# A change to a kernel

A Trainium2 kernel in Tile for eight cores. Each change is traced through the code before it is run; then its result is given, and at the end why.

## The inputs

From the reference program:

~~~python
kernel_name = 'mk_metaformer_d1_conv_nhwc96_887088'
~~~

The reference program's inputs, by name, type and shape, before any split over the cores:

~~~text
x: bfloat16 [2, 384, 384, 96]
L0_conv_Wr: bfloat16 [96, 6]
L0_conv_Wqkv: bfloat16 [6, 96, 48]
L0_conv_Wo: bfloat16 [6, 16, 96]
L0_conv_projW: bfloat16 [96, 96]
L0_conv_projb: bfloat16 [96]
L0_ffn_W1: bfloat16 [384, 96]
L0_ffn_b1: bfloat16 [384]
L0_ffn_W2: bfloat16 [96, 384]
L0_ffn_b2: bfloat16 [96]
~~~

## The kernel

This version passes the check below.

~~~python
import math
import concourse.bass as bass
from concourse import mybir
from concourse.libnrt import TRN2_NUM_CORES_PER_NODE, PhysicalAddress, get_dma_mask_from_physical, logical_to_physical_core_id
from concourse.kernels.custom_comms.operand import DstId, remote_transfer
dt = mybir.dt
BF, F32, F16, I16 = dt.bfloat16, dt.float32, dt.float16, dt.int16
A = mybir.AluOpType
AF = mybir.ActivationFunctionType
AX = mybir.AxisListType
PSUM = bass.MemoryType.PSUM
DRAM = bass.MemoryType.DRAM
C = 96
NH = 6
HD = 16
KS = 64
BW = 6
NT = 2 * BW
GB = 3
GW = GB * BW
ROWS = GW * NH
BIG = 3.0e38
MAGIC = 1.5 * 2.0 ** 31
def input_shard_spec():
    return {"x": ("core_a", ("core_b", "hbm"), None, None)}
def quant_e5m2(nc, ap16):
    nc.vector.tensor_scalar(ap16.bitcast(I16), ap16.bitcast(I16), MAGIC, MAGIC, A.add, A.subtract)
class Op:
    __slots__ = ("name", "prio", "opts", "fn", "after", "uses", "psum", "frees", "lat", "eng", "end", "left", "outs")
class Plan:
    CROSS, SAME = 0.2, 0.11
    def __init__(self, nbufs, banks, start, weight, window):
        self.ops, self.nbufs, self.nbanks = {}, nbufs, banks
        self.free = dict(start)
        self.users = {}
        self.readers = {}
        self.weight, self.window = weight, window
    def add(self, name, prio, opts, fn, after=(), uses=(), psum=0, frees=(), lat=0.0):
        op = Op()
        op.name, op.prio, op.fn, op.psum, op.lat = name, prio, fn, psum, lat
        op.opts = opts if isinstance(opts, list) else [opts]
        op.after, op.uses, op.frees = list(after), list(uses), list(frees)
        op.end, op.outs = None, []
        assert name not in self.ops, name
        self.ops[name] = op
        for u in op.uses:
            self.users.setdefault(u, []).append(op)
        for f in op.frees:
            self.readers.setdefault(f, []).append(op)
    def run(self, tick=None):
        ops, free = self.ops, self.free
        for op in ops.values():
            deps = [ops[a] for a in op.after]
            for tag, i in op.uses:
                deps += self.users.get((tag, i - self.nbufs[tag]), [])
            op.after = deps
            op.left = len(deps)
            for q in deps:
                q.outs.append(op)
        ready = [op for op in ops.values() if op.left == 0]
        bank_free = [0.0] * self.nbanks
        held = {}
        waiting = sorted(ops.values(), key=lambda q: q.prio)
        lo = 0
        count = len(ops)
        while count:
            while waiting[lo].end is not None:
                lo += 1
            limit = waiting[lo].prio + self.window
            avail = sorted(t for t in bank_free if t is not None)
            best = None
            hungry = None
            for op in ready:
                if op.psum and op.prio <= limit and (hungry is None or op.prio < hungry.prio):
                    hungry = op
            for op in ready:
                if op.prio > limit and op is not waiting[lo]:
                    continue
                tb = 0.0
                if op.psum:
                    need = op.psum if op is hungry else op.psum + hungry.psum
                    if need > len(avail):
                        if op.psum > len(avail) or op is not hungry:
                            continue
                    tb = avail[need - 1]
                pick = None
                for k, (eng, dur, *bias) in enumerate(op.opts):
                    t = max(free[eng], tb)
                    for q in op.after:
                        t = max(t, q.end + q.lat + (self.SAME if q.eng == eng else self.CROSS))
                    c = t + dur + (bias[0] if bias else 0.0)
                    if pick is None or c < pick[0]:
                        pick = (c, t, eng, dur)
                score = pick[1] + self.weight * op.prio
                if best is None or score < best[0]:
                    best = (score, op, pick)
            assert best is not None, [(q.name, q.psum) for q in ready][:20]
            _, op, (_, t, eng, dur) = best
            ready.remove(op)
            op.eng, op.end = eng, t + dur
            free[eng] = op.end if eng != "PE" else t + dur
            count -= 1
            if op.psum:
                order = sorted((q, i) for i, q in enumerate(bank_free) if q is not None)[:op.psum]
                banks = [i for _, i in order]
                for n, i in enumerate(banks):
                    bank_free[i] = None
                    key = (op.name, n)
                    held[key] = [i, len(self.readers[key]), 0.0]
                op.fn(eng, banks)
            else:
                op.fn(eng)
            for f in op.frees:
                h = held[f]
                h[1] -= 1
                h[2] = max(h[2], op.end + self.CROSS)
                if h[1] == 0:
                    bank_free[h[0]] = h[2]
            for q in op.outs:
                q.left -= 1
                if q.left == 0:
                    ready.append(q)
            if tick:
                tick(op, t)
def build(tc, ins, comm, n_batches=24):
    nc = tc.nc
    x = ins["x"]
    import contextlib
    with contextlib.ExitStack() as es:
        pool = lambda name, bufs, **kw: es.enter_context(tc.tile_pool(name=name, bufs=bufs, **kw))
        const = pool("const", 1)
        setup = pool("setup", 1)
        ps = pool("ps", 1, space=PSUM)
        dram = pool("dram", 1, space=DRAM)
        work = pool("work", 1)
        made = {}
        NBUF = dict(xt=6, xT=11, xq=1, st=2, nrm=2, lg=2, la=2, L=2, m8=2, mask=1, pos=2, posT=2, xr=2, S0=2, S1=2, Xg=2, qk=2,
                    vb=2, el=2, posb=3, mx=2, mT=2, E=2, den=2, ob=2, at=3, s2=2, ss=2, n16=2, a1=4, qT=2, hq=2, z=2, s1=2, obuf=2)
        def T(tag, i, shape, dtype, key=None, p=None):
            k = (tag, i) if key is None else (key, i)
            if k not in made:
                made[k] = (p or work).tile(shape, dtype, name=f"{key or tag}{i % NBUF[tag]}")
            return made[k]
        def bank(i, shape, dtype=F32):
            return ps.tile(shape, dtype, tag=f"x{i}", bufs=1, name=f"pst{i}")
        def copy(eng, out, in_):
            if eng == "ACT":
                nc.scalar.activation(out, in_, AF.Copy)
            elif eng == "DVE":
                nc.vector.tensor_copy(out, in_)
            else:
                nc.gpsimd.tensor_copy(out, in_)
        identf = const.tile([128, 128], F32, name="identf")
        nc.vector.memset(identf[:], 1.0)
        nc.gpsimd.affine_select(out=identf[:], in_=identf[:], pattern=[[-1, 128]], base=0,
                                channel_multiplier=1, compare_op=A.is_equal, fill=0.0)
        identb = const.tile([128, 128], BF, name="identb")
        nc.vector.tensor_copy(identb[:], identf[:])
        def load(b, nb, queues, part=range(16)):
            i, j0 = divmod(b, 4)
            j0 *= BW
            xt = T("xt", b // 2, [128, 2 * NT, C], BF)
            xv = xt[:].rearrange("p (w c) f -> p w c f", c=2)
            w0 = b % 2 * BW
            for q in part:
                c, r = divmod(q, 8)
                queues[r % len(queues)].dma_start(
                    out=xv[r * 16:(r + 1) * 16, w0:w0 + nb * BW, c, :],
                    in_=x[0, 16 * i + 8 * c + r, j0 * 16:(j0 + nb * BW) * 16, :].rearrange("(w k) f -> k w f", k=16))
        wqkv = setup.tile([C, NH, 3 * HD], BF, name="wqkv")
        nc.scalar.dma_start(out=wqkv[:], in_=ins["L0_conv_Wqkv"][:, :, :].rearrange("e i j -> i e j"))
        wr = setup.tile([C, NH], BF, name="wr")
        nc.sync.dma_start(out=wr[:], in_=ins["L0_conv_Wr"][:, :])
        load(0, 1, (nc.sync, nc.scalar))
        nc.scalar.preload_act_table_set("natural_log_exp_and_others")
        load(1, 1, (nc.sync, nc.scalar))
        onesb = const.tile([C, 1], BF, name="onesb")
        nc.vector.memset(onesb[:], 1.0)
        eps1 = const.tile([128, 1], F32, name="eps1")
        nc.vector.memset(eps1[:], 1e-6)
        eps2 = const.tile([128, 1], F32, name="eps2")
        nc.vector.memset(eps2[:], 1e-5)
        ln34 = const.tile([128, 1], F32, name="ln34")
        nc.vector.memset(ln34[:], math.log(4.0 / 3.0))
        ones_r = const.tile([128, 256], F32, name="ones_r")
        nc.vector.memset(ones_r[:], 1.0)
        cmat = const.tile([C, C], F32, name="cmat")
        nc.vector.tensor_scalar(cmat[:], identf[0:C, 0:C], -1.0 / C, None, A.add)
        cmat34 = const.tile([C, C], BF, name="cmat34")
        nc.vector.tensor_scalar(cmat34[:], identf[0:C, 0:C], 0.75, -0.75 / C, A.mult, A.add)
        identh = const.tile([128, 128], F16, name="identh")
        nc.vector.tensor_copy(identh[:], identf[:])
        negib = const.tile([128, 128], BF, name="negib")
        nc.vector.tensor_scalar(negib[:], identf[:], -1.0, None, A.mult)
        iota_s = const.tile([128, KS, BW * NH], BF, name="iota_s")
        nc.gpsimd.iota(iota_s[:], [[1, KS], [0, BW * NH]], base=1, channel_multiplier=0,
                       allow_small_or_imprecise_dtypes=True)
        slot = const.tile([128, 1], F32, name="slot")
        for hf in range(2):
            nc.gpsimd.iota(slot[hf * 64:(hf + 1) * 64, :], [[0, 1]], base=1, channel_multiplier=1,
                           allow_small_or_imprecise_dtypes=True)
        NP = BW * 3
        mts = [const.tile([C, 128], BF, name=f"mts{i}") for i in range(2)]
        obs = [const.tile([128, NP, 32], BF, name=f"obs{i}") for i in range(2)]
        vbs = [const.tile([128, NP, HD + 1], BF, name=f"vbs{i}") for i in range(2)]
        ats = [const.tile([C + 1, 512], BF, name=f"ats{i}") for i in range(3)]
        mxs = [const.tile([128, 32], BF, name=f"mxs{i}") for i in range(2)]
        for t in mts + obs + mxs:
            nc.gpsimd.memset(t[:], 0.0)
        for t in vbs:
            nc.gpsimd.memset(t[:, :, HD:HD + 1], 1.0)
        for t in ats:
            nc.gpsimd.memset(t[C:C + 1, :], 1.0)
        negsel = const.tile([C, NP, 64], BF, name="negsel")
        for p in range(3):
            nc.gpsimd.tensor_copy(negsel[p * 32:(p + 1) * 32], negib[p * 32:(p + 1) * 32, p * 32:p * 32 + NP].unsqueeze(2).broadcast_to([32, NP, 64]))
        wo = setup.tile([C, C], BF, name="wo")
        pw = setup.tile([C, C], BF, name="pw")
        w1 = setup.tile([128, 3, C], BF, name="w1")
        b1 = setup.tile([128, 3], BF, name="b1")
        w2 = setup.tile([C, 3 * 128], BF, name="w2")
        pb = setup.tile([C + 1, C], BF, name="pb")
        b2 = setup.tile([C + 1, C], BF, name="b2")
        def load_weights(eng):
            for p in range(3):
                for hf in range(2):
                    nc.sync.dma_start(out=wo[p * 32 + hf * HD:p * 32 + (hf + 1) * HD, :], in_=ins["L0_conv_Wo"][p + 3 * hf, :, :])
            nc.sync.dma_start(out=pw[:], in_=ins["L0_conv_projW"][:, :])
            nc.sync.dma_start(out=pb[C:C + 1, :], in_=ins["L0_conv_projb"][:].unsqueeze(0))
            nc.sync.dma_start(out=b2[C:C + 1, :], in_=ins["L0_ffn_b2"][:].unsqueeze(0))
            nc.sync.dma_start(out=w1[:], in_=ins["L0_ffn_W1"][:, :].rearrange("(j p) c -> p j c", p=128))
            nc.sync.dma_start(out=b1[:], in_=ins["L0_ffn_b1"][:].rearrange("(j p) -> p j", p=128))
            nc.sync.dma_start(out=w2[:], in_=ins["L0_ffn_W2"][:, :])
        wcat = setup.tile([C, NH * 48 + NH], F32, name="wcat")
        nc.vector.tensor_copy(wcat[:, 0:288], wqkv[:].rearrange("p e j -> p (e j)"))
        nc.vector.tensor_copy(wcat[:, 288:294], wr[:])
        pc = bank(7, [C, 294])
        nc.tensor.matmul(pc[:], lhsT=cmat[:], rhs=wcat[:], start=True, stop=True)
        wc = setup.tile([C, 294], F32, name="wc")
        nc.vector.tensor_copy(wc[:], pc[:])
        wcv = wc[:, 0:288].rearrange("p (e j) -> p e j", e=NH)
        wst = const.tile([C, 13], BF, name="wst")
        nc.vector.memset(wst[:, 12:13], 1.0)
        nc.vector.tensor_copy(wst[:, 0:6], wc[:, 288:294])
        nc.vector.tensor_tensor(wst[:, 6:12], wc[:, 288:294], wst[:, 0:6], A.subtract)
        wv = const.tile([C, NH, HD + 1], BF, name="wv")
        wqk = const.tile([C, NH, 2, 32], BF, name="wqk")
        def setup_qkv(eng):
            nc.vector.tensor_copy(wv[:, :, 0:HD], wcv[:, :, 32:48])
            nc.vector.tensor_copy(wv[:, :, HD:HD + 1], wc[:, 288:294].unsqueeze(2))
            nc.vector.memset(wqk[:], 0.0)
            nc.vector.tensor_scalar(wqk[:, :, 0, 0:HD], wcv[:, :, 0:16], 0.25, None, A.mult)
            nc.vector.tensor_copy(wqk[:, :, 1, 0:HD], wcv[:, :, 16:32])
        wop = const.tile([C + 1, C], BF, name="wop")
        wopc = const.tile([C + 1, C], BF, name="wopc")
        w1t = const.tile([C, 3, 128], F16, name="w1t")
        w2t = const.tile([128, 3, C], F16, name="w2t")
        b1f = const.tile([128, 3], F32, name="b1f")
        def setup_out(eng, banks):
            pt = bank(banks[0], [C, 2, C], BF)
            nc.tensor.transpose(pt[:, 0, :], wo[:], identb[0:C, 0:C])
            nc.tensor.transpose(pt[:, 1, :], pw[:], identb[0:C, 0:C])
            wot = setup.tile([C, 2, C], BF, name="wot")
            nc.vector.tensor_copy(wot[:], pt[:])
            pp = bank(banks[1], [C, C])
            nc.tensor.matmul(pp[:], lhsT=wot[:, 0, :], rhs=wot[:, 1, :], start=True, stop=True)
            wop32 = setup.tile([C + 1, C], F32, name="wop32")
            nc.vector.tensor_copy(wop32[0:C, :], pp[:])
            nc.vector.tensor_copy(wop32[C:C + 1, :], pb[C:C + 1, :])
            wsum = setup.tile([C + 1, 1], F32, name="wsum")
            nc.vector.tensor_reduce(wsum[:], wop32[:], AX.X, A.add)
            b2h = setup.tile([C + 1, C], F16, name="b2h")
            nc.vector.tensor_copy(b2h[C:C + 1, :], b2[C:C + 1, :])
            quant_e5m2(nc, b2h[C:C + 1, :])
            nc.vector.tensor_copy(wop[0:C, :], wop32[0:C, :])
            nc.vector.tensor_tensor(wop[C:C + 1, :], wop32[C:C + 1, :], b2h[C:C + 1, :], A.add)
            nc.vector.tensor_scalar(wsum[:], wsum[:], 1.0 / C, 0.75, A.mult, A.mult)
            nc.vector.tensor_scalar(wopc[:], wop32[:], 0.75, wsum[:], A.mult, A.subtract)
        def setup_ffn(eng, banks):
            w1h = setup.tile([128, 3, C], F16, name="w1h")
            nc.vector.tensor_copy(w1h[:], w1[:])
            quant_e5m2(nc, w1h[:])
            pw1 = bank(banks[0], [C, 3, 128], F16)
            for j in range(3):
                nc.tensor.transpose(pw1[:, j, :], w1h[:, j, :], identh[:])
            nc.scalar.activation(w1t[:], pw1[:], AF.Copy)
            w2h = setup.tile([C, 3 * 128], F16, name="w2h")
            nc.vector.tensor_copy(w2h[:], w2[:])
            quant_e5m2(nc, w2h[:])
            pw2 = bank(banks[1], [128, 3, C], F16)
            for j in range(3):
                nc.tensor.transpose(pw2[:, j, :], w2h[:, j * 128:(j + 1) * 128], identh[0:C, 0:C])
            nc.scalar.activation(w2t[:], pw2[:], AF.Copy)
            b1h = setup.tile([128, 4], F16, name="b1h")
            nc.vector.memset(b1h[:], 0.0)
            nc.vector.tensor_copy(b1h[:, 0:3], b1[:])
            quant_e5m2(nc, b1h[:])
            nc.vector.tensor_copy(b1f[:], b1h[:, 0:3])
        n_units = n_batches * 3
        sizes = [1, 2] + [GB] * ((n_batches - 3) // GB)
        n_groups = len(sizes)
        first = [sum(sizes[:g]) for g in range(n_groups)]
        group_of = [g for g in range(n_groups) for _ in range(sizes[g])]
        place = [i for g in range(n_groups) for i in range(sizes[g])]
        ready = [3 * (f - 3) for f in first]
        begin = [ready[group_of[b]] - 7 - (sizes[group_of[b]] - 1) + place[b] for b in range(n_batches)]
        bat = [dict() for _ in range(n_batches)]
        grp = [dict() for _ in range(n_groups)]
        unit = [dict() for _ in range(n_units)]
        plan = Plan(NBUF, 8, dict(PE=9.0, ACT=9.0, DVE=9.0, POOL=9.0, SP=9.0), 0.08, 9.0)
        add = plan.add
        nop = lambda *a: None
        add(("load", 0), begin[0], ("SP", 0.0), nop)
        add(("load", 1), begin[0], ("SP", 0.0), nop, lat=3.0)
        add(("weights",), begin[0], ("SP", 7.3), load_weights, lat=2.5)
        add(("setup_qkv",), begin[0] + 3, ("DVE", 0.7), setup_qkv)
        add(("setup_out",), begin[0] + 6, ("DVE", 3.0), setup_out, after=[("weights",)], psum=2)
        add(("setup_ffn",), begin[0] + 7, ("DVE", 2.0), setup_ffn, after=[("weights",), ("setup_out",)], psum=2)
        for nm in ("setup_out", "setup_ffn"):
            add((nm, "done"), begin[0] + 7, ("DVE", 0.0), nop, after=[(nm,)], frees=[((nm,), 0), ((nm,), 1)])
        def gt(g, tag, shape, dtype, key=None):
            t = T(tag, g, shape(GB), dtype, key)
            return t[tuple(slice(0, d) for d in shape(sizes[g]))]
        def stage_a(b):
            d, g, bi, p0 = bat[b], group_of[b], place[b], begin[b]
            gd = grp[g]
            ld = [("load", b)] if b < 2 else [("load", b - b % 2, q) for q in range(4)]
            xt = lambda: T("xt", b // 2, [128, 2 * NT, C], BF)[:, b % 2 * NT:(b % 2 + 1) * NT, :]
            d["xt"] = xt
            if b >= 2 and b % 2 == 0:
                for q in range(4):
                    add(("load", b, q), min(begin[b:b + 2]) - 6 + q * .5, ("SP", 2.3), lambda e, q=q: load(b, 2, (nc.sync,), range(4 * q, 4 * q + 4)),
                        uses=[("xt", b // 2)], lat=2.5)
            xT = d["xT"] = lambda: T("xT", b, [C, NT * 128], BF)
            xq = lambda: T("xq", b, [C, NT * 128], BF)
            for half in range(2):
                def tr(e, bk, half=half):
                    pt = d["pt", half] = bank(bk[0], [C, 6, 128], BF)
                    for t in range(6):
                        nc.tensor.transpose(pt[:, t, :], xt()[:, half * 6 + t, :], identb[:])
                def ev(e, half=half):
                    copy(e, xT()[:, half * 768:(half + 1) * 768], d["pt", half][:].rearrange("p a b -> p (a b)"))
                add(("tr", b, half), p0 + .2 + .4 * half, ("PE", .36), tr, after=ld, uses=[("xt", b // 2)], psum=1)
                add(("xT", b, half), p0 + .3 + .4 * half, [("DVE", .47), ("ACT", .69)], ev, after=[("tr", b, half)], uses=[("xT", b)],
                    frees=[(("tr", b, half), 0)])
            def sq(e):
                if e == "ACT":
                    nc.scalar.activation(xq()[:], xT()[:], AF.Square)
                else:
                    nc.gpsimd.tensor_tensor(xq()[:], xT()[:], xT()[:], A.mult)
            add(("xq", b), p0 + .7, [("POOL", 3.04, -1.0), ("ACT", 1.39)], sq, after=[("xT", b, 0), ("xT", b, 1)], uses=[("xq", b), ("xT", b)])
            def stats(e, bk):
                pst = d["pst"] = bank(bk[0], [128, NT, 14])
                for t in range(NT):
                    sl = slice(t * 128, (t + 1) * 128)
                    nc.tensor.matmul(pst[:, t, 0:13], lhsT=xT()[:, sl], rhs=wst[:], start=True, stop=True)
                    nc.tensor.matmul(pst[:, t, 13:14], lhsT=xq()[:, sl], rhs=onesb[:], start=True, stop=True)
            add(("stats", b), p0 + 1.8, ("PE", .8), stats, after=[("xq", b)], uses=[("xq", b), ("xT", b)], psum=1)
            add(("st", b), p0 + 1.9, [("ACT", .19), ("DVE", .24)],
                lambda e: copy(e, gt(g, "st", lambda n: [128, n * NT, 14], F32)[:, bi * NT:(bi + 1) * NT, :], d["pst"][:]),
                after=[("stats", b)], uses=[("st", g)], frees=[(("stats", b), 0)])
        def stage_k(g):
            gd, n, p0 = grp[g], sizes[g], ready[g] - 9
            rows = n * BW * NH
            st = lambda: gt(g, "st", lambda n: [128, n * NT, 14], F32)
            sq = lambda: gt(g, "nrm", lambda n: [128, n * NT], F32, "sq")
            var = lambda: gt(g, "nrm", lambda n: [128, n * NT], F32, "var")
            rs = gd["rs"] = lambda: gt(g, "nrm", lambda n: [128, n * NT], F32, "rs")
            lg = lambda: gt(g, "lg", lambda n: [128, n * NT, NH], F32)
            la = lambda: gt(g, "la", lambda n: [128, 2, n * BW, NH], F32)
            L = lambda: gt(g, "L", lambda n: [n * BW * NH, 256], F32)
            m8 = lambda: gt(g, "m8", lambda n: [n * BW * NH, 8], F32)
            mask = lambda: gt(g, "mask", lambda n: [n * BW * NH, 256], F32)
            cum = lambda: gt(g, "mask", lambda n: [n * BW * NH, 256], F32, "cum")
            pos = lambda: gt(g, "pos", lambda n: [n * BW * NH, 256], BF)
            posT = gd["posT"] = lambda: gt(g, "posT", lambda n: [128, 2, n * BW * NH], BF)
            posd = gd["posd"] = lambda: T("pos", g, [ROWS, 256], BF, "posd", dram)
            stats = [("st", b) for b in range(first[g], first[g] + n)]
            add(("nsq", g), p0 + 4.1, ("DVE", .09), lambda e: nc.vector.tensor_scalar(sq(), st()[:, :, 12], 1.0 / C, None, A.mult),
                after=stats, uses=[("nrm", g), ("st", g)])
            add(("nsq2", g), p0 + 4.1, ("DVE", .11), lambda e: nc.vector.tensor_tensor(sq(), sq(), sq(), A.mult), after=[("nsq", g)], uses=[("nrm", g)])
            add(("nvar", g), p0 + 4.1, ("DVE", .11), lambda e: nc.vector.scalar_tensor_tensor(var(), st()[:, :, 13], 1.0 / C, sq(), A.mult, A.subtract),
                after=[("nsq2", g)], uses=[("nrm", g), ("st", g)])
            add(("nmax", g), p0 + 4.1, ("DVE", .09), lambda e: nc.vector.tensor_scalar(var(), var(), 0.0, None, A.max), after=[("nvar", g)], uses=[("nrm", g)])
            add(("nln", g), p0 + 4.15, ("ACT", .22), lambda e: nc.scalar.activation(var(), var(), AF.Ln, bias=eps1[:]), after=[("nmax", g)], uses=[("nrm", g)])
            add(("nexp", g), p0 + 4.15, ("ACT", .12), lambda e: nc.scalar.activation(rs(), var(), AF.Exp, scale=-0.5), after=[("nln", g)], uses=[("nrm", g)])
            add(("lg", g), p0 + 4.2, ("DVE", .08 + .07 * n), lambda e: nc.vector.tensor_tensor(lg(), st()[:, :, 0:6], st()[:, :, 6:12], A.add),
                after=stats, uses=[("lg", g), ("st", g)])
            add(("la", g), p0 + 4.3, ("DVE", .08 + .07 * n), lambda e: nc.vector.tensor_tensor(
                la().rearrange("p c w h -> p w c h"), lg().rearrange("p (w c) h -> p w c h", c=2),
                rs().rearrange("p (w c) -> p w c", c=2).unsqueeze(3).broadcast_to([128, n * BW, 2, NH]), A.mult),
                after=[("lg", g), ("nexp", g)], uses=[("lg", g), ("la", g), ("nrm", g)])
            def lt(e, bk):
                pl = gd["pl"] = bank(bk[0], [rows, 256])
                for c in range(2):
                    nc.tensor.transpose(pl[:, c * 128:(c + 1) * 128], la()[:, c, :, :].rearrange("p w h -> p (w h)"), identf[:])
            add(("lt", g), p0 + 4.3, ("PE", .43), lt, after=[("la", g)], uses=[("la", g)], psum=1)
            add(("L", g), p0 + 4.4, [("ACT", .26), ("DVE", .33)], lambda e: copy(e, L(), gd["pl"][:]), after=[("lt", g)], uses=[("L", g)], frees=[(("lt", g), 0)])
            add(("mr", g, -1), p0 + 4.5, ("DVE", .01), lambda e: nc.vector.memset(L()[:, 0:1], BIG), after=[("L", g)], uses=[("L", g)])
            for r in range(8):
                at = p0 + 4.6 + .4 * r
                add(("m8", g, r), at, ("DVE", .34), lambda e: nc.vector.max(m8(), L()), after=[("mr", g, r - 1)], uses=[("L", g), ("m8", g)])
                add(("mr", g, r), at + .1, ("DVE", .34), lambda e: nc.vector.match_replace(L(), m8(), L(), -BIG), after=[("m8", g, r)], uses=[("L", g), ("m8", g)])
            add(("mask", g), p0 + 8.2, ("DVE", .2), lambda e: nc.vector.tensor_scalar(mask(), L(), -0.9 * BIG, None, A.is_le),
                after=[("mr", g, 7)], uses=[("L", g), ("mask", g)])
            add(("cum", g), p0 + 8.3, ("DVE", .58), lambda e: nc.vector.tensor_tensor_scan(cum(), ones_r[0:rows, :], mask(), 0.0, A.mult, A.add),
                after=[("mask", g)], uses=[("mask", g)])
            add(("pos", g), p0 + 8.4, ("DVE", .34), lambda e: nc.vector.tensor_tensor(pos(), cum(), mask(), A.mult), after=[("cum", g)], uses=[("mask", g), ("pos", g)])
            add(("posd", g), p0 + 8.5, ("SP", .57), lambda e: nc.sync.dma_start(out=posd()[0:rows], in_=pos()), after=[("pos", g)], uses=[("pos", g)], lat=2.0)
            def pt(e, bk):
                pp = gd["pp"] = bank(bk[0], [128, 2, 128], BF)
                for c in range(2):
                    nc.tensor.transpose(pp[:, c, 0:rows], pos()[:, c * 128:(c + 1) * 128], identb[0:rows, 0:rows])
            add(("pt", g), p0 + 9.1, ("PE", .1), pt, after=[("pos", g)], uses=[("pos", g)], psum=1)
            add(("posT", g), p0 + 9.15, [("DVE", .18), ("ACT", .24)], lambda e: copy(e, posT(), gd["pp"][:, :, 0:rows]), after=[("pt", g)], uses=[("posT", g)],
                frees=[(("pt", g), 0)])
        def stage_g(b):
            d, g, bi, p0 = bat[b], group_of[b], place[b], 3 * b
            gd = grp[g]
            xt = d["xt"]
            xr = lambda: T("xr", b, [128, NT, C], BF)
            S = lambda c: T(f"S{c}", b, [128, KS, BW * NH], BF)
            Xg = lambda: T("Xg", b, [C, NH, BW, KS], BF)
            qk = d["qk"] = lambda: T("qk", b, [C, 2, 2, BW, KS], BF)
            vb = d["vb"] = vbs[b % 2]
            el = d["el"] = lambda: T("el", b, [128, NP], F32)
            posb = d["ST"] = lambda: T("posb", b, [128, BW, 3, 256], BF)
            add(("xr", b), p0 - 8, ("POOL", 2.06), lambda e: nc.gpsimd.tensor_tensor(
                xr()[:], xt(), gd["rs"]()[:, bi * NT:(bi + 1) * NT].unsqueeze(2).broadcast_to([128, NT, C]), A.mult),
                after=[("nexp", g)], uses=[("xr", b), ("nrm", g), ("xt", b // 2)])
            for c in range(2):
                for part in range(2):
                    def sel(e, c=c, part=part):
                        sl = slice(part * 32, part * 32 + 32)
                        nc.vector.tensor_tensor(S(c)[:, sl, :], iota_s[:, sl, :],
                                                gd["posT"]()[:, c, bi * 36:(bi + 1) * 36].unsqueeze(1).broadcast_to([128, 32, 36]), A.is_equal)
                    add(("sel", b, c, part), p0 - 7.6 + c + .2 * part, ("DVE", .67), sel, after=[("posT", g)], uses=[(f"S{c}", b), ("posT", g)])
            for w in range(BW):
                def gather(e, bk, w=w):
                    px = d["pg", w] = bank(bk[0], [C, KS, NH])
                    for c in range(2):
                        nc.tensor.matmul(px[:], lhsT=xr()[:, 2 * w + c, :], rhs=S(c)[:, :, w * NH:(w + 1) * NH], start=c == 0, stop=c == 1)
                at = p0 - 6 + w // 2 + .12 + .34 * (w % 2)
                add(("ga", b, w), at, ("PE", .34), gather, after=[("xr", b)] + [("sel", b, c, q) for c in range(2) for q in range(2)],
                    uses=[("xr", b), ("S0", b), ("S1", b)], psum=1)
                add(("Xg", b, w), at + .08, [("ACT", .37), ("DVE", .46)],
                    lambda e, w=w: copy(e, Xg()[:, :, w, :], d["pg", w][:].rearrange("p s h -> p h s")),
                    after=[("ga", b, w)], uses=[("Xg", b)], frees=[(("ga", b, w), 0)])
            allg = [("Xg", b, w) for w in range(BW)]
            for k in range(2):
                for hf in range(2):
                    def proj(e, bk, k=k, hf=hf):
                        pz = d["pz", k, hf] = bank(bk[0], [C, BW * KS])
                        for p in range(3):
                            nc.tensor.matmul(pz[p * 32:(p + 1) * 32, :], lhsT=wqk[:, p + 3 * hf, k, :], rhs=Xg()[:, p + 3 * hf, :, :], start=True, stop=True)
                    at = p0 - 3 + 2 * k
                    add(("pj", b, k, hf), at, ("PE", .2), proj, after=allg + [("setup_qkv",)], uses=[("Xg", b)], psum=1)
                    add(("qk", b, k, hf), at + .1 + .2 * hf, [("ACT", .37), ("DVE", .46)],
                        lambda e, k=k, hf=hf: copy(e, qk()[:, k, hf, :, :].rearrange("p w s -> p (w s)"), d["pz", k, hf][:]),
                        after=[("pj", b, k, hf)], uses=[("qk", b)], frees=[(("pj", b, k, hf), 0)])
            def value(e, bk):
                pV = d["pV"] = bank(bk[0], [128, NP, HD + 1])
                for w in range(BW):
                    for p in range(3):
                        for hf in range(2):
                            h = p + 3 * hf
                            nc.tensor.matmul(pV[hf * 64:(hf + 1) * 64, w * 3 + p, :], lhsT=Xg()[:, h, w, :], rhs=wv[:, h, :], start=True, stop=True)
            add(("va", b), p0 - 2, ("PE", .57), value, after=allg + [("setup_qkv",)], uses=[("Xg", b)], psum=1)
            add(("vb", b), p0 - 1.8, [("DVE", .36), ("ACT", .31)], lambda e: copy(e, vb[:, :, 0:HD], d["pV"][:, :, 0:HD]), after=[("va", b)], uses=[("vb", b)],
                frees=[(("va", b), 0)])
            add(("el", b), p0 - 1.8, ("ACT", .07), lambda e: nc.scalar.activation(el()[:], d["pV"][:, :, HD], AF.Exp, scale=-1.0), after=[("va", b)], uses=[("el", b)],
                frees=[(("va", b), 0)])
            def pd(e):
                pv = gd["posd"]()[:].rearrange("(w h p) t -> h w p t", p=3, h=2)
                for hf in range(2):
                    nc.sync.dma_start(out=posb()[hf * 64:(hf + 1) * 64],
                                      in_=pv[hf, bi * BW:(bi + 1) * BW].rearrange("w p t -> w (p t)").partition_broadcast(64))
            add(("posb", b), p0 - 3, ("SP", 3.3), pd, after=[("posd", g)], uses=[("posb", b), ("pos", g)], lat=8.0)
            for u in range(3):
                def sc(e, u=u):
                    v = posb()[:, u * 2:(u + 1) * 2]
                    nc.vector.tensor_scalar(v, v, slot[:], None, A.is_equal)
                add(("ST", b, u), p0 + 1 + u * .3, ("DVE", .53), sc, after=[("posb", b)], uses=[("posb", b)])
        def stage_s(b):
            d, p0 = bat[b], 3 * b
            qk, el, vb = d["qk"], d["el"], d["vb"]
            mx, mT, ob = mxs[b % 2], mts[b % 2], obs[b % 2]
            d["ob"] = ob
            E = lambda: T("E", b, [128, 3, BW, KS], BF)
            den = lambda: T("den", b, [128, NP], F32)
            def smax(e, bk):
                p1 = d["p1"] = [bank(i, [128, 512]) for i in bk]
                for w in range(BW):
                    for p in range(3):
                        for hf in range(2):
                            nc.tensor.matmul(p1[p][hf * 64:(hf + 1) * 64, w * KS:(w + 1) * KS], lhsT=qk()[p * 32:(p + 1) * 32, 0, hf, w, :],
                                             rhs=qk()[p * 32:(p + 1) * 32, 1, hf, w, :], start=True, stop=True)
            add(("s1", b), p0, ("PE", .35), smax, after=[("qk", b, k, hf) for k in range(2) for hf in range(2)], uses=[("qk", b)], psum=3)
            for p in range(3):
                def smax2(e, p=p):
                    nc.vector.tensor_reduce(mx[:, 0:NP].rearrange("q (w p) -> q p w", p=3)[:, p, :],
                                            d["p1"][p][:, 0:BW * KS].rearrange("q (w k) -> q w k", k=KS), AX.X, A.max)
                add(("mx", b, p), p0 + .1 + .06 * p, ("DVE", .47), smax2, after=[("s1", b)], uses=[("mx", b)], frees=[(("s1", b), p)])
            def maxT(e, bk):
                pm = d["pm"] = bank(bk[0], [C, 128], BF)
                for p in range(3):
                    nc.tensor.transpose(pm[p * 32:(p + 1) * 32, :], mx[:], identb[:])
            add(("mt", b), p0 + .6, ("PE", .16), maxT, after=[("mx", b, p) for p in range(3)], uses=[("mx", b)], psum=1)
            add(("mT", b), p0 + .65, [("DVE", .13), ("ACT", .16)], lambda e: copy(e, mT[:], d["pm"][:]), after=[("mt", b)], uses=[("mT", b)], frees=[(("mt", b), 0)])
            def sexp(e, bk):
                p2 = d["p2"] = [bank(i, [128, 512]) for i in bk]
                for w in range(BW):
                    for p in range(3):
                        rows = slice(p * 32, (p + 1) * 32)
                        for hf in range(2):
                            dst = p2[p][hf * 64:(hf + 1) * 64, w * KS:(w + 1) * KS]
                            nc.tensor.matmul(dst, lhsT=qk()[rows, 1, hf, w, :], rhs=qk()[rows, 0, hf, w, :], start=True, stop=False)
                            nc.tensor.matmul(dst, lhsT=negsel[rows, w * 3 + p, :], rhs=mT[rows, hf * 64:(hf + 1) * 64],
                                             start=False, stop=True)
            add(("s2", b), p0 + 1, ("PE", .75), sexp, after=[("mT", b)], uses=[("qk", b), ("mT", b)], psum=3)
            for p in range(3):
                add(("E", b, p), p0 + 1.16 + .2 * p, ("ACT", .37),
                    lambda e, p=p: nc.scalar.activation(E()[:, p].rearrange("q w k -> q (w k)"), d["p2"][p][:, 0:BW * KS], AF.Exp),
                    after=[("s2", b)], uses=[("E", b)], frees=[(("s2", b), p)])
            def sout(e, bk):
                pO = d["pO"] = [bank(i, [128, 512]) for i in bk]
                for w in range(BW):
                    for p in range(3):
                        i = w * 3 + p
                        for hf in range(2):
                            sl = slice(hf * 64, hf * 64 + 64)
                            nc.tensor.matmul(pO[hf][sl, i * 17:i * 17 + 17], lhsT=E()[sl, p, w, :], rhs=vb[sl, i, :], start=True, stop=True)
            add(("so", b), p0 + 2, ("PE", .55), sout, after=[("E", b, p) for p in range(3)] + [("vb", b)], uses=[("E", b), ("vb", b)], psum=2)
            for hf in range(2):
                sl = slice(hf * 64, hf * 64 + 64)
                pO = lambda hf=hf, sl=sl: d["pO"][hf][sl, 0:NP * 17].rearrange("q (i j) -> q i j", j=17)
                add(("den", b, hf), p0 + 2.2, ("DVE", .09), lambda e, sl=sl, pO=pO: nc.vector.scalar_tensor_tensor(
                    den()[sl], el()[sl], 1.0, pO()[:, :, HD], A.add, A.mult), after=[("so", b), ("el", b)], uses=[("den", b), ("el", b)])
                add(("ob", b, hf), p0 + 2.3, ("DVE", .37), lambda e, hf=hf, sl=sl, pO=pO: nc.vector.tensor_tensor(
                    ob[sl, :, hf * HD:(hf + 1) * HD], pO()[:, :, 0:HD], den()[sl].unsqueeze(2).broadcast_to([64, NP, HD]), A.mult),
                    after=[("rcp", b)], uses=[("den", b), ("ob", b)], frees=[(("so", b), hf)])
            add(("rcp", b), p0 + 2.25, ("DVE", .18), lambda e: nc.vector.reciprocal(den()[:], den()[:]), after=[("den", b, 0), ("den", b, 1)], uses=[("den", b)])
        def stage_u(v):
            b, u = divmod(v, 3)
            d, ud, t0, p0 = bat[b], unit[v], u * 4, v + 3
            at = ats[v % 3]
            xT, xt, ob = d["xT"], d["xt"], d["ob"]
            s2 = lambda: T("s2", v, [128, 4, C], F32)
            ss = lambda: T("ss", v, [128, 4], F32)
            r2 = lambda: T("ss", v, [128, 4], F32, "r2")
            n16 = lambda: T("n16", v, [128, 4, C], F16)
            a1 = lambda: T("a1", v, [128, 4, C], BF)
            qT = lambda: T("qT", v, [C, 512], F16)
            hq = lambda: T("hq", v, [128, 3, 512], F16)
            z = lambda: T("z", v, [128, 4, C], F16)
            s1 = lambda: T("s1", v, [128, 4, C], F32)
            obuf = lambda: T("obuf", b // 2, [128, 2 * NT, C], BF)[:, (b % 2) * NT + t0:(b % 2) * NT + t0 + 4, :]
            def sct(e, bk):
                pA = ud["pA"] = bank(bk[0], [C, 2, 256])
                for wi in range(2):
                    for p in range(3):
                        nc.tensor.matmul(pA[p * 32:(p + 1) * 32, wi, :], lhsT=ob[:, (u * 2 + wi) * 3 + p, :], rhs=d["ST"]()[:, u * 2 + wi, p, :],
                                         start=True, stop=True)
            add(("sct", v), p0, ("PE", .32), sct, after=[("ob", b, 0), ("ob", b, 1), ("ST", b, u)], uses=[("ob", b), ("posb", b)], psum=1)
            add(("at", v), p0 + .06, [("ACT", .48), ("DVE", .6)], lambda e: copy(e, at[0:C, :], ud["pA"][:].rearrange("p a b -> p (a b)")),
                after=[("sct", v)], uses=[("at", v)], frees=[(("sct", v), 0)])
            def cen(e, bk):
                px = ud["px"] = bank(bk[0], [128, 4, C])
                for t in range(4):
                    nc.tensor.matmul(px[:, t, :], lhsT=xT()[:, (t0 + t) * 128:(t0 + t + 1) * 128], rhs=cmat34[:], start=True, stop=False)
                    nc.tensor.matmul(px[:, t, :], lhsT=at[:, t * 128:(t + 1) * 128], rhs=wopc[:], start=False, stop=True)
            add(("px", v), p0 + .3, ("PE", .35), cen, after=[("at", v), ("setup_out", "done")], uses=[("at", v), ("xT", b)], psum=1)
            add(("s2_", v), p0 + .36, ("ACT", .37), lambda e: nc.scalar.activation(s2()[:], ud["px"][:], AF.Square), after=[("px", v)], uses=[("s2", v)])
            add(("ss", v), p0 + .5, ("DVE", .47), lambda e: nc.vector.tensor_reduce(ss()[:], s2()[:], AX.X, A.add), after=[("s2_", v)], uses=[("s2", v), ("ss", v)])
            add(("ln", v), p0 + .62, ("ACT", .19), lambda e: nc.scalar.activation(ss()[:], ss()[:], AF.Ln, bias=eps2[:], scale=16.0 / 9.0 / C),
                after=[("ss", v)], uses=[("ss", v)])
            add(("r2", v), p0 + .62, ("ACT", .19), lambda e: nc.scalar.activation(r2()[:], ss()[:], AF.Exp, scale=-0.5, bias=ln34[:]), after=[("ln", v)], uses=[("ss", v)])
            add(("n16", v), p0 + .78, ("DVE", .47), lambda e: nc.vector.tensor_tensor(
                n16()[:], ud["px"][:], r2()[:].unsqueeze(2).broadcast_to([128, 4, C]), A.mult), after=[("r2", v)], uses=[("ss", v), ("n16", v)], frees=[(("px", v), 0)])
            add(("n16q", v), p0 + .8, ("DVE", .17), lambda e: quant_e5m2(nc, n16()[:]), after=[("n16", v)], uses=[("n16", v)])
            def res(e, bk):
                pa = ud["pa"] = bank(bk[0], [128, 4, C])
                for t in range(4):
                    nc.tensor.matmul(pa[:, t, :], lhsT=at[:, t * 128:(t + 1) * 128], rhs=wop[:], start=True, stop=True)
            add(("pa", v), p0 + .56, ("PE", .18), res, after=[("at", v), ("setup_out", "done")], uses=[("at", v)], psum=1)
            add(("a1", v), p0 + .7, [("ACT", .37), ("DVE", .46)], lambda e: copy(e, a1()[:], ud["pa"][:]), after=[("pa", v)], uses=[("a1", v)], frees=[(("pa", v), 0)])
            def utr(e, bk):
                pq = ud["pq"] = bank(bk[0], [C, 4, 128], F16)
                for t in range(4):
                    nc.tensor.transpose(pq[:, t, :], n16()[:, t, :], identh[:])
            add(("pq", v), p0 + 1.08, ("PE", .22), utr, after=[("n16q", v)], uses=[("n16", v)], psum=1)
            add(("qT", v), p0 + 1.14, [("DVE", .33), ("ACT", .48)], lambda e: copy(e, qT()[:], ud["pq"][:].rearrange("p a b -> p (a b)")),
                after=[("pq", v)], uses=[("qT", v)], frees=[(("pq", v), 0)])
            for j in range(3):
                def hid(e, bk, j=j):
                    ph = ud["ph", j] = bank(bk[0], [128, 512])
                    nc.tensor.matmul(ph[:], lhsT=w1t[:, j, :], rhs=qT()[:], start=True, stop=True)
                def relu(e, j=j):
                    if e == "ACT":
                        nc.scalar.activation(hq()[:, j, :], ud["ph", j][:], AF.Relu, bias=b1f[:, j:j + 1])
                    else:
                        nc.vector.tensor_scalar(hq()[:, j, :], ud["ph", j][:], b1f[:, j:j + 1], 0.0, A.add, A.max)
                add(("ph", v, j), p0 + 1.24 + .14 * j, ("PE", .22), hid, after=[("qT", v), ("setup_ffn", "done")], uses=[("qT", v)], psum=1)
                add(("hq", v, j), p0 + 1.3 + .14 * j, [("ACT", .57), ("DVE", .66)], relu, after=[("ph", v, j)], uses=[("hq", v)], frees=[(("ph", v, j), 0)])
            add(("hqq", v), p0 + 1.7, ("DVE", .47), lambda e: quant_e5m2(nc, hq()[:]), after=[("hq", v, j) for j in range(3)], uses=[("hq", v)])
            def out(e, bk):
                py = ud["py"] = bank(bk[0], [128, 4, C])
                for t in range(4):
                    for j in range(3):
                        nc.tensor.matmul(py[:, t, :], lhsT=hq()[:, j, t * 128:(t + 1) * 128], rhs=w2t[:, j, :], start=j == 0, stop=j == 2)
            add(("py", v), p0 + 2.06, ("PE", .52), out, after=[("hqq", v)], uses=[("hq", v)], psum=1)
            add(("z", v), p0 + 2.13, [("ACT", .37), ("DVE", .46)], lambda e: copy(e, z()[:], ud["py"][:]), after=[("py", v)], uses=[("z", v)], frees=[(("py", v), 0)])
            eng = dict(POOL=nc.gpsimd, DVE=nc.vector)
            add(("s1_", v), p0 + 2.25, [("POOL", .86, -2.5), ("DVE", .46)], lambda e: eng[e].tensor_tensor(s1()[:], z()[:], a1()[:], A.add),
                after=[("z", v), ("a1", v)], uses=[("z", v), ("a1", v), ("s1", v)])
            add(("o", v), p0 + 2.3, [("POOL", .86, -2.5), ("DVE", .46)], lambda e: eng[e].tensor_tensor(obuf(), s1()[:], xt()[:, t0:t0 + 4, :], A.add),
                after=[("s1_", v)], uses=[("s1", v), ("obuf", b // 2), ("xt", b // 2)])
        for b in range(n_batches):
            stage_a(b)
        for g in range(n_groups):
            stage_k(g)
        for b in range(n_batches):
            stage_g(b)
            stage_s(b)
        for v in range(n_units):
            stage_u(v)
        chunks = [(v, 6) for v in range(0, n_units - 6, 6)] + [(n_units - 6, 3), (n_units - 3, 2), (n_units - 1, 1)]
        for k, (v0, nu) in enumerate(chunks):
            pair = v0 // 6
            ov = lambda pair=pair, q=(v0 % 6) * 4, nu=nu: T("obuf", pair, [128, 2 * NT, C], BF)[:, q:q + nu * 4, :]
            done = [("o", v) for v in range(v0, v0 + nu)]
            for n, (eng, dur, lat, fn, wait, after) in enumerate(comm(k, v0, nu, ov)):
                add(("comm", k, n), v0 + nu + 5 + wait, (eng, dur), fn, after=[("comm", k, q) for q in after] if after else done,
                    uses=[] if after else [("obuf", pair)], lat=lat)
        ET = mybir.EngineType
        with tc.manual_schedule(engines={ET.PE, ET.Activation, ET.DVE, ET.Pool, ET.SP}):
            plan.run()
        return plan
def kernel(tc, ins, outs):
    nc = tc.nc
    out = outs[0]
    NODE = TRN2_NUM_CORES_PER_NODE
    pid = nc.sync.partition_id()
    CHUNKS = [6] * 11 + [3, 2, 1]
    gath = [nc.dram_tensor(f"gath{k}", [8, 128, 4 * nu * C], BF) for k, nu in enumerate(CHUNKS)]
    stage = [nc.dram_tensor(f"stage{k}", [16, 32 * nu, C], BF) for k, nu in enumerate(CHUNKS)]
    def comm(k, v0, nu, ov):
        WH = 32 * nu
        last = nu < 6
        i, w0 = divmod(v0, 12)
        w0 *= 32
        def stage_out(eng, part):
            o = ov()[:].rearrange("p (w c) f -> p w c f", c=2)
            def put(dst):
                for q in part:
                    if last:
                        w, c = divmod(q, 2)
                        nc.sync.dma_start(out=dst[8 * c:8 * c + 8, w * 16:(w + 1) * 16, :], in_=o[:, w, c, :])
                    else:
                        c, r = divmod(q, 8)
                        nc.sync.dma_start(out=dst[8 * c + r, :, :].rearrange("(w k) f -> k w f", k=16),
                                          in_=o[r * 16:(r + 1) * 16, :, c, :])
            with tc.If(pid == 0) as here:
                put(out[0, 16 * i:16 * i + 16, w0:w0 + WH, :])
            with here.Else():
                put(stage[k])
        def exchange(eng):
            dst = gath[k][:, :, :]
            src = stage[k][:, :, :].flatten().rearrange("(p f) -> p f", p=128)
            for arm in tc.SwitchCoreId([mybir.EngineType.Pool], n=2 * NODE):
                lg, me, nid = arm.logical, arm.pa.phys, arm.node_id_4 & 1
                rank = lg % 8
                first = lg - rank
                at = lambda r: logical_to_physical_core_id(first + r, nid, trn_type="TRN2")
                pa = PhysicalAddress.from_phys(at(0))
                mask = get_dma_mask_from_physical(me, at(0))
                if rank == 0:
                    cc.wait_entry_barrier(synchronizes=[])
                    total = sum(get_dma_mask_from_physical(at(r), at(0)).bit_count() for r in range(1, 8))
                    cc.wait_inc(cc.sems[k], total, acquire=[dst])
                else:
                    cc.remote_dma_fused([remote_transfer(dst_ids=[DstId(rid=pa.rid, pnc=pa.pnc)], dma_engine_mask=mask,
                                                         remote_sem=cc.sems[k].sem, src=src, dst=gath[k][rank, :, :])])
        def store(eng, r0, r1):
            queue = nc.scalar if eng == "ACT" else nc.sync
            with tc.If((pid_act if eng == "ACT" else pid) == 0):
                h0 = (r0 % 4) * 96
                rows = out[r0 // 4, h0:h0 + (r1 - r0) * 96, w0:w0 + WH, :].rearrange("(r i) w f -> r i (w f)", i=96)
                queue.dma_start(out=rows[:, 16 * i:16 * i + 16, :], in_=gath[k][r0:r1, :, :].rearrange("r (h a) f -> r h (a f)", a=8))
        pieces = nu if last else 4
        ops = [("SP", 2.3, 3.0 if last else 5.0, lambda e, q=q: stage_out(e, range(4 * q, 4 * q + 4)), 0.1 * q, None) for q in range(pieces)]
        ops.append(("POOL", .9, 6.0 if last else 12.0, exchange, .5 if last else 1.5, range(pieces)))
        if last:
            ops += [(eng, .7, 0.0, lambda e, r0=r0, r1=r1: store(e, r0, r1), 1.5, [pieces]) for eng, r0, r1 in (("SP", 1, 4), ("SP", 4, 8))]
        else:
            step = .6 if k < 9 else .3
            ops += [("SP", 2.0, 0.0, lambda e, r=r: store(e, r, r + 1), 2.5 + step * r, [pieces]) for r in range(1, 8)]
        return ops
    with tc.collective(replica_groups=[list(range(8))], shared_outs=[t[:, :, :] for t in gath], sems=len(CHUNKS)) as cc:
        build(tc, ins, comm)
~~~

## The check

Each version is built for the chip and then run in the instruction-level simulator with its race detector on. The run must end, and the outputs must be finite and agree with the reference within bounds. A version can fail by a data race, a semaphore race, a deadlock, NaN or inf, wrong values, a read of memory that it has not written, or a refusal by the build. The simulator fills memory that was never written with NaN and refuses most reads of bytes that still belong to an earlier tile. Tile gives a tile its slot at its first write; tiles of one tag take their slots in the order in which the code first writes them, while other ready work may be reordered; a deadlock over slots is found when the kernel is built.

## Change 1, to the kernel above

~~~diff
--- before.py
+++ after.py
@@ -135,7 +135,7 @@
         work = pool("work", 1)
         made = {}
         NBUF = dict(xt=6, xT=11, xq=1, st=2, nrm=2, lg=2, la=2, L=2, m8=2, mask=1, pos=2, posT=2, xr=2, S0=2, S1=2, Xg=2, qk=2,
-                    vb=2, el=2, posb=3, mx=2, mT=2, E=2, den=2, ob=2, at=3, s2=2, ss=2, n16=2, a1=4, qT=2, hq=2, z=2, s1=2, obuf=2)
+                    vb=2, el=2, posb=4, mx=2, mT=2, E=2, den=2, ob=2, at=3, s2=2, ss=2, n16=2, a1=4, qT=2, hq=2, z=2, s1=2, obuf=2)
         def T(tag, i, shape, dtype, key=None, p=None):
             k = (tag, i) if key is None else (key, i)
             if k not in made:
@@ -329,7 +329,7 @@
             d["xt"] = xt
             if b >= 2 and b % 2 == 0:
                 for q in range(4):
-                    add(("load", b, q), min(begin[b:b + 2]) - 6 + q * .5, ("SP", 2.3), lambda e, q=q: load(b, 2, (nc.sync,), range(4 * q, 4 * q + 4)),
+                    add(("load", b, q), min(begin[b:b + 2]) - 6 + q * .5, ("SP" if b < 6 else "POOL", 2.3), lambda e, q=q: load(b, 2, (nc.sync if b < 6 else nc.gpsimd,), range(4 * q, 4 * q + 4)),
                         uses=[("xt", b // 2)], lat=2.5)
             xT = d["xT"] = lambda: T("xT", b, [C, NT * 128], BF)
             xq = lambda: T("xq", b, [C, NT * 128], BF)
@@ -475,7 +475,7 @@
                 for hf in range(2):
                     nc.sync.dma_start(out=posb()[hf * 64:(hf + 1) * 64],
                                       in_=pv[hf, bi * BW:(bi + 1) * BW].rearrange("w p t -> w (p t)").partition_broadcast(64))
-            add(("posb", b), p0 - 3, ("SP", 3.3), pd, after=[("posd", g)], uses=[("posb", b), ("pos", g)], lat=8.0)
+            add(("posb", b), p0 - 2, ("SP", 3.3), pd, after=[("posd", g)], uses=[("posb", b), ("pos", g)], lat=8.0)
             for u in range(3):
                 def sc(e, u=u):
                     v = posb()[:, u * 2:(u + 1) * 2]
@@ -688,8 +688,8 @@
                 rows = out[r0 // 4, h0:h0 + (r1 - r0) * 96, w0:w0 + WH, :].rearrange("(r i) w f -> r i (w f)", i=96)
                 queue.dma_start(out=rows[:, 16 * i:16 * i + 16, :], in_=gath[k][r0:r1, :, :].rearrange("r (h a) f -> r h (a f)", a=8))
         pieces = nu if last else 4
-        ops = [("SP", 2.3, 3.0 if last else 5.0, lambda e, q=q: stage_out(e, range(4 * q, 4 * q + 4)), 0.1 * q, None) for q in range(pieces)]
-        ops.append(("POOL", .9, 6.0 if last else 12.0, exchange, .5 if last else 1.5, range(pieces)))
+        ops = [("SP", 2.3, 3.0 if last else 8.0, lambda e, q=q: stage_out(e, range(4 * q, 4 * q + 4)), 0.1 * q, None) for q in range(pieces)]
+        ops.append(("POOL", .9, 6.0 if last else 16.0 if k > 8 else 24.0, exchange, .5 if last else 1.5, range(pieces)))
         if last:
             ops += [(eng, .7, 0.0, lambda e, r0=r0, r1=r1: store(e, r0, r1), 1.5, [pieces]) for eng, r0, r1 in (("SP", 1, 4), ("SP", 4, 8))]
         else:
~~~

### Trace

1. The hunks in order.
   - `posb=3` becomes `posb=4`: one more work tile of shape `[128, BW, 3, 256]` BF.
   - Load ops with `b >= 6` move from SP and `nc.sync` to POOL and `nc.gpsimd`; xt tiles and DRAM `x` are touched.
   - The `posb` op's priority goes from `p0 - 3` to `p0 - 2`.
   - In `comm`, `lat` goes from 5.0 to 8.0 for stage_out, and from 12.0 to 16.0 or 24.0 for the exchange. These are planner numbers only.

2. Can the planner and `T` disagree over four slots? `T` names the tile `f"{key or tag}{i % NBUF[tag]}"`, so batches 0 to 3 take posb0 to posb3 and batch 4 takes posb0. `run` adds `self.users.get((tag, i - self.nbufs[tag]))`, so ("posb",4) waits for all users of batch 0: posb, the three ST and the three sct ops. Batch 23 takes posb3 after batch 19. Both read the same NBUF dict, so rotation is consistent.

3. Does the extra slot fit? One posb tile is 6·3·256·2 = 9216 B per partition. The work pool has bufs=1 and one name per slot, so each name holds its own bytes. Work pool, bytes per partition:
   - xt 6·4608 = 27648; xT 11·3072 = 33792; xq 3072; st 2·2016 = 4032; sq, var, rs 864: 69408.
   - lg 1728, la 1728, L 2048, m8 64, mask and cum 2048, pos 1024, posT 864: 9504, running 78912.
   - xr 4608, S0 and S1 18432, Xg 9216, qk 6144, el 144: running 117456.
   - posb 4·9216 = 36864: running 154320.
   - E 4608, den 144, s2 3072, ss and r2 64, n16 1536, a1 3072, qT 2048, hq 6144, z 1536, s1 3072, obuf 9216: running 188832.

4. Const pool: identf 512, identb 256, identh 256, negib 256, ones_r 1024, cmat 384, cmat34 192, iota_s 4608, mts 512, obs 2304, vbs 1224, ats 3072, mxs 128, negsel 2304, wqk 768, wv 204, wop and wopc 384, w1t 768, w2t 576, small ones (onesb, eps1, eps2, ln34, slot, wst, b1f) 56. Sum 19788.
   Setup pool: wqkv 576, wr 12, wo and pw 384, w1 576, b1 6, w2 768, pb and b2 384, wcat and wc 2352, wot 384, wop32 384, wsum 4, b2h 192, w1h 576, w2h 768, b1h 8. Sum 7374. All three pools are entered in one ExitStack and stay open to the end of `build`.

5. Total: 188832 + 19788 + 7374 = 215994 B before padding. The Trainium skill's SBUF page gives 224 KiB active per partition on trn2, less 16 KiB of DMA-descriptor scratch, so about 208 KiB = 212992 B usable. The new total is 3002 B over. The old one, 215994 − 9216 = 206778 B, is 6214 B under, which agrees with the passing state. Padding to 32 B per tile only adds. Every name is written in the build: posb3 first at batch 3, for instance. No slot goes back to another tag, since each name holds its own bytes and all three pools stay open to the end of `build`. The overrun therefore stands, unless the reserve is smaller than the page's approximate figure.

6. Is a load from `nc.gpsimd` legal? `x` was already copied by `nc.sync` into a BF tile, and the DMA page allows casts only from GpSimd, so the dtypes match and no cast arises. A plain copy of 16 partitions by 12 windows by 96 elements needs nothing special. Tile orders the xt write against its readers with semaphores, whichever queue issues it.

7. Could POOL stall in a cycle? Rank 0's exchange waits in `cc.wait_inc(cc.sems[k], total, ...)` for the other ranks. Those ranks send after their own stage_out and never wait on rank 0's later work in the printed lines. A load behind that wait on rank 0 is delayed, not blocked for ever. The plan emits ops only when `op.left == 0`, a topological order, so one core's queues cannot cross. The internals of `cc` are not printed.

8. Priority `p0 - 2` and the larger `lat` values alter only emission order. The `after` and `uses` lists stay: posb still follows ("posd", g), and ST still follows posb. Whether the heuristic meets `assert best is not None` cannot be settled by hand; bank frees are unchanged.

9. Ranking: the space overrun is met first, at build time, on every schedule. The queue move, the rotation and the plan numbers show no fault. The forecast is that allocation is refused for lack of SBUF, with the doubt resting on the exact size of the reserve, since the excess is only about 3 KB.

Verdict before the run: the build refuses it (chance of passing: 29 in 100).

### Result

The version was refused by the build.

~~~text
ValueError: Not enough space for pool "work" with 184.6875 kb per partition, max_allocated=0 in MemoryType.SB. There was 180.96875 kb per partition left
Pool allocated at kernel.py:153
~~~

## Trying a fix

Step 5 found this fault. The message puts "work" at 184.6875 kb, or 189120 B, against 180.96875 kb, or 185312 B, left: 3808 B too much, set off by the 9216 B of `posb=4`. Dropping one `xT` slot (3072 B) and one `s1` slot (1536 B) frees 4608 B.

~~~diff
--- before.py
+++ after.py
@@ -135,6 +135,6 @@
         work = pool("work", 1)
         made = {}
-        NBUF = dict(xt=6, xT=11, xq=1, st=2, nrm=2, lg=2, la=2, L=2, m8=2, mask=1, pos=2, posT=2, xr=2, S0=2, S1=2, Xg=2, qk=2,
-                    vb=2, el=2, posb=4, mx=2, mT=2, E=2, den=2, ob=2, at=3, s2=2, ss=2, n16=2, a1=4, qT=2, hq=2, z=2, s1=2, obuf=2)
+        NBUF = dict(xt=6, xT=10, xq=1, st=2, nrm=2, lg=2, la=2, L=2, m8=2, mask=1, pos=2, posT=2, xr=2, S0=2, S1=2, Xg=2, qk=2,
+                    vb=2, el=2, posb=4, mx=2, mT=2, E=2, den=2, ob=2, at=3, s2=2, ss=2, n16=2, a1=4, qT=2, hq=2, z=2, s1=1, obuf=2)
         def T(tag, i, shape, dtype, key=None, p=None):
             k = (tag, i) if key is None else (key, i)
~~~

The pool falls to 184512 B, 800 B under the limit, with four posb slots kept. `T` and `run` both read NBUF, so the rotation stays consistent. The last `xT` use, `px`, ranks before the write ten batches later, and `o` of one unit before `s1_` of the next. The remaining risk is a stalled plan, or a fault in the moved loads that the refusal hid; both look smaller than the space gain. Chance of passing: 84 in 100.

The patched version passed the check.

The run confirms that the pool now fits and that the moved loads, new priorities and `lat` values pass together; none was tested alone, and the patched version was not run on a chip. The patch cures the fault and keeps the whole change. It gives up one `xT` and one `s1` slot: `s1_` now waits for `o` of the unit before, and an `xT` write for the batch ten back.

## Why change 1 failed

The deciding rule is that the pools `const`, `setup` and `work`, all open at once, must fit together in a partition, each tile padded to 32 B. It comes from the message, and the Trainium skill's SBUF page, with roughly 208 KiB usable, agrees. Before the change `work` needed 179904 B, and the 5408 B then to spare protected these lines.

On a chip. The build refuses this version, so no program exists and nothing reaches a chip.

The trace in hindsight. The forecast of a refusal was right. Step 5 decided it, on the sums of steps 3 and 4, which recount correctly as unpadded bytes. Its margins, "3002 B over" and "6214 B under", are for unpadded bytes against the page's rounded 208 KiB; by the message they are 3808 B over and 5408 B under. The 32 B padding alone adds 288 B to `work`. The doubt about the size of the reserve is settled by the space that the message gives as left.

Step 7 is false in "Rank 0's exchange waits in" `cc.wait_inc` and in "A load behind that wait on rank 0 is delayed": by default `cc.wait_inc` executes nothing and holds no engine; later accesses to the buffers in `acquire=[dst]` wait. Step 8 is too narrow in "alter only emission order": `run` also picks the engine of an op with several options, and its PSUM banks, from the planned times, so these can change too. Step 8 left the planner's assertion open. The size in the message counts tiles that `T` makes only while `plan.run` calls the ops, so the planner had got at least as far as the last of these tiles, and no failed assertion was reported. The patched version, with the same priorities and `lat` values, passed. No second fault showed.

To carry over. When a change raises a slot count in a nearly full SBUF pool, add every tile of all pools open together, rounded up to 32 B, and compare with about 208 KiB per partition. An excess of a few KiB is enough for a refusal.
